# A change to a kernel

A Trainium2 kernel in raw Bass. Each change is traced through the code before it is run; then its result is given, and at the end why.

## The inputs

From the reference program:

~~~python
kernel_name = 'mk_gnn_preln_d4_gnn_r32_960b0e'
~~~

The reference program's inputs, by name, type and shape:

~~~text
x: float32 [3125, 64]
src: int32 [50000]
dst: int32 [50000]
edge_attr_32: float32 [50000, 32]
edge_type_16: int32 [50000]
edge_type_8: int32 [50000]
L0_gnn_weight: float32 [16, 64, 64]
L1_gnn_W_l: float32 [64, 64]
L1_gnn_b_l: float32 [64]
L1_gnn_W_r: float32 [64, 64]
L2_gnn_w1: float32 [160, 64]
L2_gnn_b1: float32 [64]
L2_gnn_w2: float32 [64, 64]
L2_gnn_b2: float32 [64]
L2_gnn_w3: float32 [128, 64]
L2_gnn_b3: float32 [64]
L2_gnn_w4: float32 [64, 64]
L2_gnn_b4: float32 [64]
L2_gnn_gamma: float32 [64]
L2_gnn_beta: float32 [64]
L3_gnn_rule_ids: int32 [4]
L3_gnn_W_r: float32 [8, 64, 64]
L3_gnn_Wq_w: float32 [64, 64]
L3_gnn_Wq_bias: float32 [64]
L3_gnn_Wk_w: float32 [192, 64]
L3_gnn_Wk_bias: float32 [64]
L3_gnn_rule_emb: float32 [32, 64]
L3_gnn_bias: float32 [64]
L3_gnn_ln_g: float32 [64]
L3_gnn_ln_b: float32 [64]
~~~

## The kernel

This version passes the check below. Parts that the changes do not touch are left out, as marked.

~~~python
import concourse.bass as bass
from concourse import mybir
from contextlib import ExitStack
P = 128
SG = 8
def network(nc, a, out, N, E):
    fp32, i32, bf16 = mybir.dt.float32, mybir.dt.int32, mybir.dt.bfloat16
    ALU, ACT = mybir.AluOpType, mybir.ActivationFunctionType
    AX = mybir.AxisListType.X
    PE_ = mybir.EngineType.PE
    SP_ = mybir.EngineType.SP
    D = a["x"].shape[1]
# ... lines 13 to 15 left out
    NR = a["L3_gnn_rule_ids"].shape[0]
    TE = -(-E // P)
    TN = -(-N // P)
    SLOTS = -(-(TE + TN - 1) // (2 * SG)) * 2 * SG
    G = SLOTS // SG
    SC = -(-SLOTS // P)
    NT = TN + 1
    assert NT % 2 == 0 and SLOTS - (TE + TN - 1) <= 1 and G % 2 == 0
    M = NT // 2
    C = NT * D
# ... lines 26 to 29 left out
    with ctx:
        def sb(name, shape, dt=fp32):
            return ctx.enter_context(nc.sbuf_tensor(name, shape, dt))
        def sem(name):
            return ctx.enter_context(nc.semaphore(name))
        def dram(name, shape, dt=fp32):
            return nc.dram_tensor(name, shape, dt, kind="Internal").ap()
        pack_d = dram("edge_pack", (TE, 4 * P), i32)
        dst_d = dram("dst_shifted", (TE + 1, P), i32)
        ea_d = dram("edge_attr_padded", (TE * P, ED))
        table0_d = dram("table0", (NT * P, R0 * D))
# ... lines 41 to 46 stand in the diff
        def early(rows_, shape, dt=fp32):
            n = 1
            for k in shape:
                n *= k
            x = flat[0:rows_, taken[0]:taken[0] + n]
            taken[0] += n
            assert taken[0] <= SLOTS * D
            if dt != fp32:
                x = x.bitcast(dt)
            if len(shape) == 1:
                return x
            names = "abcd"[:len(shape)]
            return x.rearrange(f"p ({' '.join(names)}) -> p {' '.join(names)}", **dict(zip(names, shape)))
        ident = sb("ident", [P, P])
# ... lines 61 to 66 stand in the diff
        zero_i = early(1, [P], i32)
        w0 = early(P, [R0, D])
# ... lines 69 to 73 left out
        w1c = early(P, [4, D])
# ... lines 75 to 91 left out
        def row(name):
            return rows[:, ROWS.index(name), :].unsqueeze(1).broadcast_to([P, NT, D])
# ... lines 94 to 105 left out
        drel = sb("drel", [P, SLOTS])
        idx0 = early(P, [SLOTS], i32)
        idx1 = early(P, [SLOTS], i32)
        idx3 = sb("idx3", [P, SLOTS], i32)
        seg_start = sb("seg_start", [P, SC, P])
        seg_end = sb("seg_end", [P, SC, P])
# ... lines 112 to 134 stand in the diff
        msg = sb("msg", [P, 2, SG, D])
        stage = early(P, [4, R0 * D])
        base = sb("base", [P, SC * P])
        rule_e = sb("rule_e", [P, SC * P, NR])
        pack = early(P, [SC, 4, P], i32)
# ... lines 140 to 145 stand in the diff
        tp = [ps[:, 2048:2560], ps[:, 2560:3072]]
        eb = [ps[:, 3072:3584], ps[:, 3584:4096]]
        def rows_in(t, q):
            return t.rearrange("p a b -> p (a b)")[:, q * SC * P:(q + 1) * SC * P].rearrange("p (c k) -> p c k", c=SC)
        keep_s, keep_e, open_s, open_e, f1, f2, f3 = [rows_in(t[:, :, :], q) for t, q in ((u, 0), (u, 1), (u, 2), (v, 0), (v, 1), (v, 2), (hT, 0))]
        prob = oh[:, :, :, :].rearrange("p b s k -> p (b s k)").rearrange("p (r c k) -> p r c k", r=NR, c=SC)
# ... lines 152 to 158 stand in the diff
        carry_col = sb("carry_col", [P, SC, NR])
        def products(x, w=D):
            return x.rearrange("p (q y) -> p q y", q=2)[:, :, 0:M * w].rearrange("p q (m d) -> p q m d", d=w)
        def by_parity(t):
            return t.rearrange("p (m q) d -> p q m d", q=2)
        def row2(name):
            return rows[:, ROWS.index(name), :].unsqueeze(1).unsqueeze(1).broadcast_to([P, 2, M, D])
        def tiles(x):
            return x[:, 0:C].rearrange("p (t d) -> p t d", t=NT)
        S = {}
        def s(name):
            if name not in S:
                S[name] = sem(name)
# ... lines 172 to 181 stand in the diff
            n = [nc.snap(word & ((1 << NBITS) - 1), min_val=0, max_val=NT - 1)]
            for j in range(SG - 1):
                n.append(nc.snap(n[-1] + ((word >> (NBITS + j)) & 1), min_val=0, max_val=NT - 1))
            return n
        def tables(eng, l, half):
            for b in range(4):
                half(l, 0, b, l == 0)
            with eng.Fori(1, NT // 4) as it:
                for b in range(4):
# ... lines 191 to 206 stand in the diff
        WEIGHTS = []
        def weight(dst, src):
# ... lines 209 to 231 left out
        def _(sp):
# ... lines 233 to 247 left out
            for d, w in WEIGHTS:
                sp.dma_start(d, w).then_inc(s("weights"), 16)
            sp.dma_start(ea_d[0:E, :].rearrange("(p k) d -> p (k d)", p=16), a["edge_attr_32"].rearrange("(p k) d -> p (k d)", p=16)).then_inc(s("ea_scratch"), 16)
            sp.dma_start(ea_d[E:TE * P, :].rearrange("n d -> (n d)").unsqueeze(0), zeros[0:1, :].unsqueeze(1).broadcast_to([1, (TE * P - E) * ED // 512, 512])).then_inc(s("ea_scratch"), 16)
            def table_out(l, n, b, table):
                sp.wait_ge(s("tabA"), NT * l + n + 1)
                sp.wait_ge(s("tabB"), NT * l + n + 1)
                sp.dma_start(table[bass.ds(n * P, P), :], stage[:, b, :]).then_inc(tab[b], 16)
            def tables_out(l, table):
                with sp.Fori(0, NT // 4) as it:
                    for b in range(4):
                        table_out(l, 4 * it + b, b, table)
# ... lines 260 to 280 stand in the diff
            sp.wait_ge(s("stored"), 32)
        @block.gpsimd
# ... lines 283 to 288 stand in the diff
                                    pattern=[[-1, P]], channel_multiplier=1).then_inc(s("const"), 1)
            pool.wait_ge(s("init"), INIT)
            dflat = dst_d.rearrange("t k -> (t k)")
            pool.dma_start(dflat[0:1].unsqueeze(0), fill_i[0:1, 0:1]).then_inc(s("scratch_fill"), 16)
            pool.dma_start(dflat[E + 1:(TE + 1) * P].unsqueeze(0), fill_i[0:1, 0:(TE + 1) * P - E - 1]).then_inc(s("scratch_fill"), 16)
# ... lines 294 to 296 left out
            for c in range(SC):
                n = min(P, SLOTS - c * P)
                at_ = bass.IndirectOffsetOnAxis(ap=slot_ti[0:n, c:c + 1], axis=0)
                nc.gpsimd.indirect_dma_start(pack[0:n, c, :, :].rearrange("p a k -> p (a k)"), None, pack_d[:, :], at_).then_inc(s("packed"), 16)
                nc.gpsimd.indirect_dma_start(dprev[0:n, c, :], None, dst_d[:, :], at_).then_inc(s("packed"), 16)
                nc.gpsimd.indirect_dma_start(dnext[0:n, c, :], None, dst_d[:, :], at_, element_offset=2).then_inc(s("packed"), 16)
# ... lines 303 to 325 stand in the diff
            chain = [0]
            def link(ins):
                chain[0] += 1
                ins.then_inc(s("dve"), 1)
                dve.wait_ge(s("dve"), chain[0])
# ... lines 331 to 334 left out
            V.memset(xs[:, TN - 1:NT, :], 0.0).then_inc(s("init"), 1)
            V.memset(w1c[:], 0.0).then_inc(s("init"), 1)
            V.memset(pack[:, SC - 1, :, :], 0).then_inc(s("init"), 1)
            V.memset(dprev[:, SC - 1, :], 0).then_inc(s("init"), 1)
            V.memset(dnext[:, SC - 1, :], 0).then_inc(s("init"), 1)
            V.memset(dst_rows[:, SC - 1, :], 0).then_inc(s("init"), 1)
# ... lines 341 to 347 stand in the diff
            V.tensor_tensor(reach[:], reach[:], slot_t[:], ALU.add).then_inc(s("reach"), 1)
            dve.wait_ge(s("reach_row"), 1)
# ... lines 350 to 354 left out
            V.tensor_scalar(slot_n128[:], slot_n[:], float(P), None, ALU.mult).then_inc(s("slot_t"), 1)
# ... lines 356 to 365 left out
            src_, dst_, t16, t8 = (pack[:, :, j, :] for j in range(4))
            link(V.scalar_tensor_tensor(work[0], src_, float(R0), t16, ALU.mult, ALU.add))
            link(V.tensor_copy(work[1], src_))
# ... lines 369 to 375 stand in the diff
            for seg, other in ((seg_start, dprev), (seg_end, dnext)):
# ... lines 377 to 381 left out
            dve.sem_inc(s("tables_made"), 1)
# ... lines 383 to 385 left out
            dve.sem_inc(s("wT_sb"), 1)
            sums = [0]
# ... lines 388 to 416 stand in the diff
            def table_half(l, q, b, first=False):
# ... lines 418 to 421 left out
                if l == 0:
                    V.tensor_copy(stage[:, b, 0:512], acc[:, (b % 2) * 1024:(b % 2) * 1024 + 512]).then_inc(s("tabA"), 1)
                else:
                    V.tensor_tensor(stage[:, b, :].rearrange("p (r q d) -> p r q d", q=2, d=D)[:, :, 1, :],
# ... lines 426 to 439 stand in the diff
            link(V.tensor_scalar(rcnt[:], cnt[:], 1.0, None, ALU.max))
            link(V.reciprocal(rcnt[:], rcnt[:]))
# ... lines 442 to 487 stand in the diff
            dve.wait_ge(s("rel_ps"), 1)
            dve.wait_ge(s("rule_ps"), 1)
            V.tensor_copy(ruleT[:], aux[0:D, 512:512 + NR]).then_inc(s("rule_sb"), 1)
            link(V.tensor_scalar(rel_key[:], aux[:, 0:R3 * D].rearrange("p (r d) -> p r d", r=R3), 1.0 / D, None, ALU.mult))
            link(V.tensor_tensor(rel_key[:], rel_key[:], rows[:, ROWS.index("L3_gnn_Wk_bias"), :].unsqueeze(1).broadcast_to([P, R3, D]), ALU.add))
# ... lines 493 to 525 stand in the diff
            def run_column(t, k):
# ... lines 527 to 600 left out
            V.tensor_scalar(f1[:], f1[:], 1.0 / NR, None, ALU.mult).then_inc(s("sm"), 1)
            dve.wait_ge(s("sm_ps"), steps[0] + 1)
            link(V.tensor_copy(base[:], aux[:, 0:L]))
# ... lines 604 to 627 stand in the diff
                A.activation(std[:], var[:], ACT.Sqrt).then_inc(s("std"), 1)
            def take_transposed(dest):
                for m in range(0, M, 4):
                    n = min(4, M - m)
                    act.wait_ge(s("T_ps"), moved[0] + 1)
                    A.copy(dest[:, m:m + n, :], tp[moved[0] % 2][:, 0:n * P].rearrange("p (m k) -> p m k", m=n)).then_inc(s("T_sb"), 1)
                    moved[0] += 1
            def table_half(l, q, b, first=False):
# ... lines 636 to 639 left out
                if l == 0:
                    A.copy(stage[:, b, 512:1024], acc[:, (b % 2) * 1024 + 512:(b % 2) * 1024 + 1024]).then_inc(s("tabB"), 1)
# ... lines 642 to 651 stand in the diff
            root()
# ... lines 653 to 688 stand in the diff
        @block.tensor
        def _(pe):
            T = nc.tensor
# ... lines 692 to 698 stand in the diff
            last.then_inc(s("reach_row"), 1)
            pe.wait_ge(s("slot_t"), 1)
            for c in range(SC):
                last = T.transpose(aux[0:1, 512 + c * P:512 + (c + 1) * P], slot_n[:, c:c + 1], ident[:])
            last.then_inc(s("rows_ps"), 1)
            pe.wait_ge(s("work"), 1)
            for j in range(4):
                for c in range(SC):
                    last = T.transpose(aux[:, 512 * j + c * P:512 * j + (c + 1) * P], work[j][:, c, :], ident[:])
                last.then_inc(s("work_T"), 1)
# ... lines 709 to 712 left out
            def node_transposes(src, signal, count):
                pe.wait_ge(s(signal), count)
                for m in range(0, M, 4):
                    if moved[0] >= 2:
                        pe.wait_ge(s("T_sb"), moved[0] - 1)
                    for j in range(m, min(M, m + 4)):
                        last = T.transpose(tp[moved[0] % 2][:, (j - m) * P:(j - m + 1) * P], src[:, 2 * j:2 * j + 2, :].rearrange("p t d -> p (t d)"), ident[:])
# ... lines 720 to 731 left out
            def table_ps(l, n):
# ... lines 733 to 737 left out
                at_ = (n % 2) * 1024
                if l == 0:
                    for r in range(2):
                        last = T.matmul(acc[:, at_ + 512 * r:at_ + 512 * r + 512], lhs, w0[hf].rearrange("p r d -> p (r d)")[:, 512 * r:512 * r + 512], start=True, stop=True)
                else:
                    T.matmul(acc[:, at_:at_ + 512], lhs, wr3[hf].rearrange("p r d -> p (r d)"), start=True, stop=True)
                    last = T.matmul(acc[:, at_ + 512:at_ + 512 + D], lhs, wk1[hf], start=True, stop=True)
                last.then_inc(s("tab_ps"), 1)
# ... lines 746 to 748 left out
            def sum_into_nodes(b, n, rows_, counts=False):
                for j in range(SG):
                    last = T.matmul(acc[:, bass.ds(n[j] * D, D)], oh[:, b, j, :], rows_[:, j, :], start=False, stop=True, skip_group_check=True)
                    if counts:
# ... lines 753 to 774 stand in the diff
                table_ps(0, n)
# ... lines 776 to 786 left out
            node_products((acc, D, [(hT, w1ab[:, 0, :])]), (aux, D, [(hT, w1ab[:, 1, :])]))
# ... lines 788 to 830 stand in the diff
            node_products((acc, D, [(hT, w3[:, 0, :]), (uT, w3[:, 1, :])]))
# ... lines 832 to 835 left out
            for r in range(R3):
                last = T.matmul(aux[:, r * D:(r + 1) * D], rel_sum[0:D, r:r + 1].broadcast_to([D, P]), wk2[:], start=True, stop=True)
            last.then_inc(s("rel_ps"), 1)
            pe.wait_ge(s("rule_rows"), 16)
            T.matmul(aux[0:D, 512:512 + NR], rule_rows[:], ident[0:NR, 0:NR], start=True, stop=True).then_inc(s("rule_ps"), 1)
            pe.wait_ge(s("rule_sb"), 1)
            T.matmul(aux[:, 1024:1024 + NR], wk3[:].rearrange("p q d -> p (q d)"), ruleT[:], start=True, stop=True).then_inc(s("rule_ps"), 1)
# ... lines 843 to 846 left out
            pe.wait_ge(s("qn"), 3)
            for n in range(NT):
# ... lines 849 to 872 stand in the diff
                    T.transpose(acc[:, r * SC * P + c * P:r * SC * P + (c + 1) * P], rule_e[:, c * P:(c + 1) * P, r], ident[:])
                for e in range(2):
                    at_ = 512 + e * SC * P + c * P
                    last = T.transpose(aux[0:NR, at_:at_ + P], row_keep[:, e, c, :], ident[:])
            last.then_inc(s("sm_ps"), 1)
            for j, n in enumerate((1, 1, NR, NR)):
                pe.wait_ge(s("sm"), 2 * j + 2)
                for c in range(SC):
                    last = T.transpose(aux[0:n, 512 + c * P:512 + (c + 1) * P], row_end[:, c, 0:n], ident[:])
                last.then_inc(s("sm_ps"), 1)
                pe.wait_ge(s("sm"), 2 * j + 3)
                for c in range(SC):
                    at_ = c * P + j % 2
                    last = T.matmul(aux[:, 1024 + c * NR:1024 + (c + 1) * NR], carry[:, at_:at_ + P], ident[0:NR, 0:NR], start=True, stop=True)
                last.then_inc(s("sm_ps"), 1)
            pe.wait_ge(s("sm"), 10)
            for c in range(SC):
                last = T.transpose(aux[:, c * P:(c + 1) * P], f1[:, c, :], ident[:])
            last.then_inc(s("sm_ps"), 1)
            clear_sums()
            with pe.Fori(0, G // 2) as it:
# ... lines 894 to 900 stand in the diff
       "L2_gnn_w1", "L2_gnn_b1", "L2_gnn_w2", "L2_gnn_b2", "L2_gnn_w3", "L2_gnn_b3", "L2_gnn_w4", "L2_gnn_b4", "L2_gnn_gamma", "L2_gnn_beta",
       "L3_gnn_rule_ids", "L3_gnn_W_r", "L3_gnn_Wq_w", "L3_gnn_Wq_bias", "L3_gnn_Wk_w", "L3_gnn_Wk_bias", "L3_gnn_rule_emb", "L3_gnn_bias",
# ... lines 903 to 914 left out
~~~

## The check

Each version is built for the chip and then run in the instruction-level simulator with its race detector on. The run must end, and the outputs must be finite and agree with the reference within bounds. A version can fail by a data race, a semaphore race, a deadlock, NaN or inf, wrong values, a read of memory that it has not written, or a refusal by the build. The simulator fills memory that was never written with NaN and refuses most reads of bytes that still belong to an earlier tile.

## Change 1, to the kernel above

~~~diff
--- before.py
+++ after.py
@@ -41,6 +41,7 @@
         table1_d = dram("table1", (NT * P, D))
         table2_d = dram("table2", (NT * P, D))
         table3_d = dram("table3", (NT * P, R3 * 2 * D))
+        drel_d = dram("slot_node", (SLOTS, P), bf16)
         values = sb("values", [P, SLOTS, D])
         flat = values[:, :, :].rearrange("p s d -> p (s d)")
         taken = [0]
@@ -61,6 +62,8 @@
         ident_h = sb("ident_h", [P, P], bf16)
         iota_n = sb("iota_n", [P, P])
         iota_slot = sb("iota_slot", [P, SC])
+        iota_p = sb("iota_p", [P, 1])
+        carry_room = sb("carry_room", [P, 3 * SC * P])
         zeros = sb("zeros", [P, 512])
         ones = sb("ones", [P, 1])
         fill_i = early(1, [2 * P], i32)
@@ -112,23 +115,24 @@
         valid = sb("valid", [P, SC, P])
         xs = sb("xs", [P, NT, D])
         h = sb("h", [P, NT, D])
-        u = sb("u", [P, NT, D])
-        v = sb("v", [P, NT, D])
+        uvT = sb("uvT", [P, 3 * C])
+        u = uvT[:, 0:C].rearrange("p (t d) -> p t d", d=D)
+        v = uvT[:, C:2 * C].rearrange("p (t d) -> p t d", d=D)
+        hT = uvT[:, 2 * C:3 * C].rearrange("p (m k) -> p m k", k=P)
         mean = sb("mean", [P, NT])
         var = sb("var", [P, NT])
         std = sb("std", [P, NT])
         cnt = sb("cnt", [P, NT])
         rcnt = sb("rcnt", [P, NT])
-        hT = sb("hT", [P, M, P])
         uT = early(P, [M, P])
         qn = sb("qn", [P, 3, NT, D + NR], bf16)
-        idx_ring = sb("idx_ring", [P, 2, SG], i32)
-        got = sb("got", [P, 2, SG, 2 * D])
-        got1 = [got[:, b, :, :].rearrange("p s d -> p (s d)")[:, 0:SG * D].rearrange("p (s d) -> p s d", s=SG) for b in range(2)]
+        RING = 4
+        got1 = early(P, [RING, SG, D])
+        got3 = uvT[:, 0:RING * SG * 2 * D].rearrange("p (b s d) -> p b s d", b=RING, s=SG)
         oh = sb("oh", [P, 2, SG, P])
         oh_bytes = sb("oh_bytes", [P, 2 * SG * P])
         half = SG * P
-        ohb = oh_bytes[:, 0:half].bitcast(bf16).rearrange("p (b s k) -> p b s k", b=2, s=SG)
+        drow = oh_bytes[:, 0:half].bitcast(bf16).rearrange("p (b s k) -> p b s k", b=2, s=SG)
         ohT = oh_bytes[:, half:2 * half].bitcast(bf16).rearrange("p (b s k) -> p b s k", b=2, s=SG)
         ea = early(P, [2, SG * ED])
         eaT = early(P, [2, 2, P])
@@ -140,6 +144,7 @@
         dprev = early(P, [SC, P], i32)
         dnext = early(P, [SC, P], i32)
         work = [early(P, [SC, P]) for _ in range(4)]
+        drel_rows = early(P, [SC, P // 2]).bitcast(bf16)
         ps = ctx.enter_context(nc.psum_tensor("ps", [P, 4096], fp32))
         acc = ps[:, 0:2048]
         aux = ps[:, 2048:4096]
@@ -152,7 +157,7 @@
         total = oh_bytes[:, :].rearrange("p (r c k) -> p r c k", r=NR, c=SC)
         row_keep = sb("row_keep", [P, 2, SC, NR])
         row_end = sb("row_end", [P, SC, NR])
-        idle = got[:, :, :, :].rearrange("p b s d -> p (b s d)")
+        idle = carry_room[:, :]
         carry_keep = idle[0:NR, 0:2 * SC * P].rearrange("r (e l) -> r e l", e=2)
         carry_pen = idle[0:1, 2 * SC * P:3 * SC * P]
         carry = msg[:, :, :, :].rearrange("p b s d -> p (b s d)")[0:NR, 0:SC * P + 1]
@@ -172,10 +177,13 @@
             return S[name]
         for name in ("init", "const", "scratch", "x_in", "weights", "dst_in", "dve"):
             s(name)
-        gat = [s("gathered0"), s("gathered1")]
+        gat = [s(f"gathered{b}") for b in range(RING)]
+        drows = [s("drow_in0"), s("drow_in1")]
         eas = [s("ea_in0"), s("ea_in1")]
         tab = [s(f"table_out{b}") for b in range(4)]
         INIT = 11
+        NB = G // RING
+        assert G % RING == 0
         def slot_tiles(engine, g):
             word = nc.values_load(n_row[0:1, bass.ds(g, 1)], engines=[engine], min_val=0, max_val=(1 << (NBITS + SG - 1)) - 1,
                                   skip_runtime_bounds_check_because="counted on the chip from the destinations")
@@ -191,16 +199,14 @@
                     half(l, it, b)
             for n in range(NT // 4 * 4, NT):
                 half(l, n // 4, n % 4)
-        def skewed(eng, before, after):
-            before(0, 0)
-            with eng.Fori(0, G // 2 - 1) as it:
-                before(it, 1)
-                after(it, 0)
-                before(it + 1, 0)
-                after(it, 1)
-            before(G // 2 - 1, 1)
-            after(G // 2 - 1, 0)
-            after(G // 2 - 1, 1)
+        def groups(eng, step):
+            with eng.Fori(0, NB - 1) as it:
+                for b in range(RING):
+                    step(RING * it + b, b, G)
+            for b in range(RING):
+                step(RING * (NB - 1) + b, b, RING - b)
+        def landed(eng, l, g, b):
+            eng.wait_ge(gat[b], (l * NB + 1) * PER + (g - b) * (PER // RING))
         NW = 0
         block = ctx.enter_context(nc.Block())
         PER = SG * 16
@@ -260,21 +266,33 @@
                 for n in range(NT // 4 * 4, NT):
                     table_out(l, n, n % 4, table)
             tables_out(0, table0_d)
-            for l, (src_, table) in enumerate(((h, table1_d), (u, table2_d))):
+            sp.wait_ge(s("work"), 1)
+            sp.dma_start(drel_d[0:(SC - 1) * P, :].rearrange("(c p) k -> p c k", p=P), drel_rows[:, 0:SC - 1, :]).then_inc(s("drel_out"), 16)
+            sp.dma_start(drel_d[(SC - 1) * P:SLOTS, :], drel_rows[0:SLOTS - (SC - 1) * P, SC - 1, :]).then_inc(s("drel_out"), 16)
+            sp.wait_ge(s("drel_out"), 32)
+            for l, (src_, table) in enumerate(((h[:], table1_d), (u, table2_d))):
                 sp.wait_ge(s("plain_table"), l + 1)
-                sp.dma_start(table.rearrange("(t p) d -> p t d", p=P), src_[:]).then_inc(s("plain_table_out"), 16)
+                sp.dma_start(table.rearrange("(t p) d -> p t d", p=P), src_).then_inc(s("plain_table_out"), 16)
             def ea_in(g, b):
                 n = slot_tiles(SP_, g)
                 t = [nc.snap(g * SG + j - n[j], min_val=0, max_val=TE - 1) for j in range(SG)]
                 sp.wait_ge(s("eaT_ps"), g + 1)
                 for j in range(SG):
                     sp.dma_start(ea[:, b, j * ED:(j + 1) * ED], ea_d[bass.ds(t[j] * P, P), :]).then_inc(eas[b], 16)
+            def drow_in(k, g, b):
+                sp.wait_ge(s("ohT"), k * G + g + 1)
+                sp.dma_start(drow[:, b], drel_d[bass.ds(g * SG, SG), :].rearrange("t k -> (t k)").unsqueeze(0).broadcast_to([P, SG * P])
+                             .rearrange("p (s k) -> p s k", s=SG)).then_inc(drows[b], 16)
             sp.wait_ge(s("ea_scratch"), 32)
             sp.wait_ge(s("n_row"), 1)
             with sp.Fori(0, G // 2) as it:
                 for b in range(2):
+                    drow_in(0, 2 * it + b, b)
                     ea_in(2 * it + b, b)
             tables_out(1, table3_d)
+            with sp.Fori(0, G // 2) as it:
+                for b in range(2):
+                    drow_in(1, 2 * it + b, b)
             sp.wait_ge(s("x_done"), 1)
             sp.dma_start(out[0:(TN - 1) * P, :].rearrange("(t p) d -> p t d", p=P), xs[:, 0:TN - 1, :]).then_inc(s("stored"), 16)
             sp.dma_start(out[(TN - 1) * P:N, :], xs[0:NLAST, TN - 1, :]).then_inc(s("stored"), 16)
@@ -283,6 +301,7 @@
         def _(pool):
             nc.gpsimd.iota(iota_n[:], pattern=[[1, P]], base=0, channel_multiplier=0, allow_small_or_imprecise_dtypes=True).then_inc(s("const"), 1)
             nc.gpsimd.iota(iota_slot[:], pattern=[[P, SC]], base=0, channel_multiplier=1, allow_small_or_imprecise_dtypes=True).then_inc(s("const"), 1)
+            nc.gpsimd.iota(iota_p[:], pattern=[[1, 1]], base=0, channel_multiplier=1, allow_small_or_imprecise_dtypes=True).then_inc(s("const"), 1)
             nc.gpsimd.memset(ident[:], 0.0).then_inc(s("ident0"), 1)
             pool.wait_ge(s("ident0"), 1)
             nc.gpsimd.affine_select(out=ident[:], in_=ident[:], compare_op=ALU.not_equal, fill=1.0, base=0,
@@ -303,23 +322,31 @@
             pool.wait_ge(s("weights"), NW)
             nc.gpsimd.indirect_dma_start(rule_rows[:], None, a["L3_gnn_rule_emb"][:, :],
                                          bass.IndirectOffsetOnAxis(ap=rule_ids[:, 0:1], axis=0)).then_inc(s("rule_rows"), 16)
-            def gather(l, table, dest):
-                with pool.Fori(0, G // 2) as it:
-                    for b in range(2):
-                        pool.wait_ge(s("idx"), l * G + 2 * it + b + 1)
-                        pool.sem_inc(s("gathers_begun"), 1)
-                        for j in range(SG):
-                            nc.gpsimd.indirect_dma_start(dest(b, j), None, table, bass.IndirectOffsetOnAxis(ap=idx_ring[:, b, j:j + 1], axis=0)).then_inc(gat[b], 16)
+            def gather(l, g, table, dest, idx):
+                b = g % RING
+                for j in range(SG):
+                    at_ = bass.IndirectOffsetOnAxis(ap=idx[:, g * SG + j:g * SG + j + 1], axis=0)
+                    nc.gpsimd.indirect_dma_start(dest[:, b, j, :], None, table, at_).then_inc(gat[b], 16)
+            pool.wait_ge(s("tables_made"), 1)
             for b in range(4):
                 pool.wait_ge(tab[b], 16 * len(range(b, NT, 4)))
-            gather(0, table0_d.rearrange("n (r d) -> (n r) d", d=D), lambda b, j: got1[b][:, j, :])
-            pool.wait_ge(s("plain_table_out"), 16)
-            gather(1, table1_d[:, :], lambda b, j: got1[b][:, j, :])
-            pool.wait_ge(s("plain_table_out"), 32)
-            gather(2, table2_d[:, :], lambda b, j: got1[b][:, j, :])
+            for g in range(G):
+                if g >= RING:
+                    pool.wait_ge(s("used"), g - RING + 3)
+                gather(0, g, table0_d.rearrange("n (r d) -> (n r) d", d=D), got1, idx0)
+            for l, table in ((1, table1_d), (2, table2_d)):
+                pool.wait_ge(s("plain_table_out"), 16 * l)
+                for g in range(G):
+                    if g >= RING:
+                        pool.wait_ge(s("used"), l * G + g - RING + 3)
+                    gather(l, g, table[:, :], got1, idx1)
             for b in range(4):
                 pool.wait_ge(tab[b], 32 * len(range(b, NT, 4)))
-            gather(3, table3_d.rearrange("n (r d) -> (n r) d", d=2 * D), lambda b, j: got[:, b, j, :])
+            for g in range(G):
+                if g >= RING:
+                    pool.wait_ge(s("scored"), g - RING + 3)
+                    pool.wait_ge(s("values"), g - RING + 1)
+                gather(3, g, table3_d.rearrange("n (r d) -> (n r) d", d=2 * D), got3, idx3)
         @block.vector
         def _(dve):
             V = nc.vector
@@ -341,7 +368,7 @@
             V.memset(base[:, SLOTS:], 0.0).then_inc(s("init"), 1)
             link(V.memset(rule_e[:, SLOTS:, :], 0.0))
             dve.wait_ge(s("dst_in"), 32)
-            dve.wait_ge(s("const"), 3)
+            dve.wait_ge(s("const"), 4)
             link(V.tensor_scalar(reach_i[:], dst_rows[:, :, P - 1], 7, None, ALU.arith_shift_right))
             link(V.tensor_tensor(reach[:], reach_i[:], iota_slot[:], ALU.add))
             link(V.tensor_scalar(slot_t[:], iota_slot[:], float(TE - 1), 1e6, ALU.is_ge, ALU.mult))
@@ -369,7 +396,7 @@
             link(V.scalar_tensor_tensor(work[2], src_, float(R3), t8, ALU.mult, ALU.add))
             for c in range(SC):
                 link(V.tensor_scalar(work[3][:, c, :], dst_[:, c, :], slot_n128[:, c:c + 1], None, ALU.subtract))
-            dve.sem_inc(s("work"), 1)
+            V.tensor_copy(drel_rows, work[3]).then_inc(s("work"), 1)
             link(V.tensor_scalar(valid[:], work[3], 0.0, None, ALU.is_ge))
             link(V.tensor_scalar(seg_start[:], work[3], float(P - 1), None, ALU.is_le))
             link(V.tensor_tensor(valid[:], valid[:], seg_start[:], ALU.mult))
@@ -388,29 +415,27 @@
             def normed(x, name=None):
                 link(V.tensor_reduce(mean[:], x, AX, ALU.add))
                 link(V.tensor_scalar(mean[:], mean[:], 1.0 / D, None, ALU.mult))
-                link(V.tensor_tensor(v[:], x, mean[:].unsqueeze(2).broadcast_to([P, NT, D]), ALU.subtract))
-                link(V.tensor_tensor(u[:], v[:], v[:], ALU.mult))
-                link(V.tensor_reduce(var[:], u[:], AX, ALU.add))
+                link(V.tensor_tensor(v, x, mean[:].unsqueeze(2).broadcast_to([P, NT, D]), ALU.subtract))
+                link(V.tensor_tensor(u, v, v, ALU.mult))
+                link(V.tensor_reduce(var[:], u, AX, ALU.add))
                 V.tensor_scalar(var[:], var[:], 1.0 / D, EPS, ALU.mult, ALU.add).then_inc(s("var"), 1)
                 sums[0] += 1
                 dve.wait_ge(s("std"), sums[0])
                 link(V.reciprocal(std[:], std[:]))
             def pre_norm():
                 normed(xs[:])
-                V.scalar_tensor_tensor(h[:], v[:], 0.0, std[:].unsqueeze(2).broadcast_to([P, NT, D]), ALU.max, ALU.mult).then_inc(s("h"), 1)
-            def build_onehots(l, g, b):
-                dests = [ohb] * (l in (2, 3)) + [oh] * (l != 3)
-                for dest in dests:
-                    last = V.tensor_tensor(dest[:, b], iota_n[:].unsqueeze(1).broadcast_to([P, SG, P]),
-                                           drel[:, bass.ds(g * SG, SG)].unsqueeze(2).broadcast_to([P, SG, P]), ALU.is_equal)
-                last.then_inc(s("oh"), 1)
+                V.scalar_tensor_tensor(h[:], v, 0.0, std[:].unsqueeze(2).broadcast_to([P, NT, D]), ALU.max, ALU.mult).then_inc(s("h"), 1)
+            def onehots(g, b):
+                V.tensor_tensor(oh[:, b], iota_n[:].unsqueeze(1).broadcast_to([P, SG, P]),
+                                drel[:, bass.ds(g * SG, SG)].unsqueeze(2).broadcast_to([P, SG, P]), ALU.is_equal).then_inc(s("oh"), 1)
+            def onehots_T(k, g, b):
+                dve.wait_ge(drows[b], (k * G // 2 + 1) * 16 + (g - b) * 8)
+                V.tensor_scalar(ohT[:, b], drow[:, b], iota_p[:, 0:1], None, ALU.is_equal).then_inc(s("ohT"), 1)
             def three_parts(x, rest, cols, signal):
                 link(V.tensor_copy(qn[:, 0, :, cols], x))
                 link(V.tensor_tensor(rest, x, qn[:, 0, :, cols], ALU.subtract))
                 link(V.tensor_copy(qn[:, 1, :, cols], rest))
                 V.tensor_tensor(qn[:, 2, :, cols], rest, qn[:, 1, :, cols], ALU.subtract).then_inc(s(signal), 1)
-            def stage_indices(idx, g, b):
-                V.tensor_copy(idx_ring[:, b, :], idx[:, bass.ds(g * SG, SG)]).then_inc(s("idx"), 1)
             dve.wait_ge(s("x_in"), 32)
             pre_norm()
             evens = [0]
@@ -426,14 +451,14 @@
                                     acc[:, (b % 2) * 1024 + 512:(b % 2) * 1024 + 512 + D].unsqueeze(1).broadcast_to([P, R3, D]),
                                     rel_key[:], ALU.add).then_inc(s("tabA"), 1)
             tables(dve, 0, table_half)
-            def simple_loop(l, idx):
+            def simple_loop(l):
                 with dve.Fori(0, G // 2) as it:
                     for b in range(2):
                         g = 2 * it + b
                         dve.wait_ge(s("used"), l * G + g + 1)
-                        stage_indices(idx, g, b)
-                        build_onehots(l, g, b)
-            simple_loop(0, idx0)
+                        onehots(g, b)
+            dve.sem_inc(s("ohT"), 2)
+            simple_loop(0)
             dve.wait_ge(s("used"), 2 + G)
             link(V.tensor_tensor(xs[:], xs[:], tiles(acc), ALU.add))
             link(V.tensor_copy(cnt[:], acc[:, C:C + NT]))
@@ -442,46 +467,49 @@
             pre_norm()
             dve.wait_ge(s("h"), 2)
             dve.sem_inc(s("plain_table"), 1)
-            simple_loop(1, idx1)
+            simple_loop(1)
             dve.wait_ge(s("used"), 2 + 2 * G)
-            V.tensor_tensor(u[:], tiles(acc), rcnt[:].unsqueeze(2).broadcast_to([P, NT, D]), ALU.mult).then_inc(s("u"), 1)
+            V.tensor_tensor(u, tiles(acc), rcnt[:].unsqueeze(2).broadcast_to([P, NT, D]), ALU.mult).then_inc(s("u"), 1)
             dve.wait_ge(s("node_mm"), 1 * M)
-            link(V.tensor_tensor(by_parity(u[:]), products(acc), row2("L1_gnn_b_l"), ALU.add))
-            V.tensor_scalar(v[:], u[:], 0.0, None, ALU.min).then_inc(s("elu_in"), 1)
-            link(V.scalar_tensor_tensor(u[:], u[:], 0.0, xs[:], ALU.max, ALU.add))
+            link(V.tensor_tensor(by_parity(u), products(acc), row2("L1_gnn_b_l"), ALU.add))
+            V.tensor_scalar(v, u, 0.0, None, ALU.min).then_inc(s("elu_in"), 1)
+            link(V.scalar_tensor_tensor(u, u, 0.0, xs[:], ALU.max, ALU.add))
             dve.wait_ge(s("elu_exp"), 1)
-            link(V.scalar_tensor_tensor(xs[:], v[:], -1.0, u[:], ALU.add, ALU.add))
+            link(V.scalar_tensor_tensor(xs[:], v, -1.0, u, ALU.add, ALU.add))
             pre_norm()
             dve.wait_ge(s("node_mm"), 2 * M)
-            V.tensor_copy(by_parity(u[:]), products(acc)).then_inc(s("plain_table"), 1)
-            link(V.tensor_tensor(by_parity(v[:]), products(aux), row2("L2_gnn_b1"), ALU.add))
-            three_parts(v[:], v[:], slice(0, D), "qn")
-            def before2(k, b):
-                g = 2 * k + b
+            V.tensor_copy(by_parity(u), products(acc)).then_inc(s("plain_table"), 1)
+            link(V.tensor_tensor(by_parity(v), products(aux), row2("L2_gnn_b1"), ALU.add))
+            three_parts(v, v, slice(0, D), "qn")
+            def before2(g, b):
+                dve.wait_ge(s("eb_ps"), g + 1)
+                onehots_T(0, g, b)
                 dve.wait_ge(s("used"), 2 * G + g + 1)
-                stage_indices(idx1, g, b)
-                build_onehots(2, g, b)
-            def after2(k, b):
-                g = 2 * k + b
-                dve.wait_ge(s("eb_ps"), g + 1)
-                dve.wait_ge(gat[b], 2 * (G // 2) * PER + (k + 1) * PER)
-                V.tensor_tensor(got1[b], eb[b].rearrange("p (s d) -> p s d", s=SG), got1[b], ALU.add).then_inc(s("edge_sum"), 1)
-            skewed(dve, before2, after2)
+                onehots(g, b)
+            def step2(g, b, left):
+                if left > 1:
+                    before2(g + 1, (b + 1) % 2)
+                dve.wait_ge(s("eb_ps"), g + 3)
+                landed(dve, 2, g, b)
+                V.tensor_tensor(got1[:, b], eb[b % 2].rearrange("p (s d) -> p s d", s=SG), got1[:, b], ALU.add).then_inc(s("edge_sum"), 1)
+            dve.sem_inc(s("edge_sum"), 1)
+            before2(0, 0)
+            groups(dve, step2)
             dve.wait_ge(s("used"), 2 + 3 * G)
-            V.tensor_copy(u[:], tiles(acc)).then_inc(s("u"), 1)
+            V.tensor_copy(u, tiles(acc)).then_inc(s("u"), 1)
             dve.wait_ge(s("node_mm"), 3 * M)
-            link(V.tensor_tensor(v[:], cnt[:].unsqueeze(2).broadcast_to([P, NT, D]), row("L2_gnn_b2"), ALU.mult))
-            V.tensor_tensor(by_parity(u[:]), by_parity(v[:]), products(acc), ALU.add).then_inc(s("u"), 1)
+            link(V.tensor_tensor(v, cnt[:].unsqueeze(2).broadcast_to([P, NT, D]), row("L2_gnn_b2"), ALU.mult))
+            V.tensor_tensor(by_parity(u), by_parity(v), products(acc), ALU.add).then_inc(s("u"), 1)
             dve.wait_ge(s("node_mm"), 4 * M)
-            V.tensor_tensor(by_parity(v[:]), products(acc), row2("L2_gnn_b3"), ALU.add).then_inc(s("silu_in"), 1)
+            V.tensor_tensor(by_parity(v), products(acc), row2("L2_gnn_b3"), ALU.add).then_inc(s("silu_in"), 1)
             dve.wait_ge(s("node_mm"), 5 * M)
             link(V.tensor_tensor(by_parity(h[:]), by_parity(h[:]), products(acc), ALU.add))
             link(V.tensor_tensor(h[:], h[:], row("L2_gnn_b4"), ALU.add))
             normed(h[:])
-            link(V.tensor_tensor(v[:], v[:], std[:].unsqueeze(2).broadcast_to([P, NT, D]), ALU.mult))
-            link(V.tensor_tensor(v[:], v[:], row("L2_gnn_gamma"), ALU.mult))
-            link(V.tensor_tensor(v[:], v[:], row("L2_gnn_beta"), ALU.add))
-            link(V.tensor_tensor(xs[:], xs[:], v[:], ALU.add))
+            link(V.tensor_tensor(v, v, std[:].unsqueeze(2).broadcast_to([P, NT, D]), ALU.mult))
+            link(V.tensor_tensor(v, v, row("L2_gnn_gamma"), ALU.mult))
+            link(V.tensor_tensor(v, v, row("L2_gnn_beta"), ALU.add))
+            link(V.tensor_tensor(xs[:], xs[:], v, ALU.add))
             pre_norm()
             dve.wait_ge(s("weights"), NW)
             V.tensor_reduce(rel_sum[:], wr3[:], AX, ALU.add).then_inc(s("rel_sum"), 1)
@@ -493,33 +521,32 @@
             dve.wait_ge(s("rule_ps"), 2)
             V.tensor_copy(key_rule[:], aux[:, 1024:1024 + NR]).then_inc(s("rule_sb"), 1)
             dve.wait_ge(s("node_mm"), 6 * M)
-            link(V.tensor_tensor(by_parity(u[:]), products(acc), row2("L3_gnn_Wq_bias"), ALU.add))
+            link(V.tensor_tensor(by_parity(u), products(acc), row2("L3_gnn_Wq_bias"), ALU.add))
             dve.sem_inc(s("u"), 1)
-            three_parts(u[:], v[:], slice(0, D), "qn")
+            three_parts(u, v, slice(0, D), "qn")
             dve.wait_ge(s("node_mm"), 7 * M)
             dve.wait_ge(s("qn"), 2)
             link(V.tensor_copy(by_parity(v[:, :, 0:NR]), products(acc, NR)))
             three_parts(v[:, :, 0:NR], v[:, :, 0:NR], slice(D, D + NR), "qn")
             tables(dve, 1, table_half)
-            def before3(k, b):
-                g = 2 * k + b
-                dve.wait_ge(s("values"), g + 1)
-                dve.wait_ge(s("scored"), g + 1)
-                dve.wait_ge(s("used"), 3 * G + g + 1)
-                stage_indices(idx3, g, b)
-                build_onehots(3, g, b)
-            def after3(k, b):
-                g = 2 * k + b
+            def before3(g, b):
                 dve.wait_ge(s("qr_ps"), g + 1)
-                dve.wait_ge(gat[b], 3 * (G // 2) * PER + (k + 1) * PER)
+                onehots_T(1, g, b)
+            def step3(g, b, left):
+                if left > 1:
+                    before3(g + 1, (b + 1) % 2)
+                dve.wait_ge(s("qr_ps"), g + 3)
+                landed(dve, 3, g, b)
                 for q in range(2):
-                    qr = acc[:, (2 * b + q) * 512:(2 * b + q) * 512 + 4 * (D + NR)].rearrange("p (s d) -> p s d", s=4)
+                    qr = acc[:, (2 * (b % 2) + q) * 512:(2 * (b % 2) + q) * 512 + 4 * (D + NR)].rearrange("p (s d) -> p s d", s=4)
                     V.tensor_copy(rule_e[:, bass.ds(g * SG + 4 * q, 4), :], qr[:, :, D:D + NR])
-                    V.tensor_tensor(msg[:, b, 4 * q:4 * q + 4, :], qr[:, :, 0:D], got[:, b, 4 * q:4 * q + 4, D:2 * D], ALU.mult).then_inc(s("prod"), 1)
+                    V.tensor_tensor(msg[:, b % 2, 4 * q:4 * q + 4, :], qr[:, :, 0:D], got3[:, b, 4 * q:4 * q + 4, D:2 * D], ALU.mult).then_inc(s("prod"), 1)
                 dve.wait_ge(s("prod"), 2 * (g + 1))
-                V.tensor_reduce(base[:, bass.ds(g * SG, SG)], msg[:, b], AX, ALU.add).then_inc(s("scored"), 1)
+                V.tensor_reduce(base[:, bass.ds(g * SG, SG)], msg[:, b % 2], AX, ALU.add).then_inc(s("scored"), 1)
             dve.sem_inc(s("scored"), 2)
-            skewed(dve, before3, after3)
+            before3(0, 0)
+            groups(dve, step3)
+            dve.wait_ge(s("values"), G)
             flat3 = lambda t: t.rearrange("p c k -> p (c k)")
             L = SC * P
             BIG = 1e38
@@ -604,24 +631,21 @@
             with dve.Fori(0, G // 2) as it:
                 for b in range(2):
                     g = 2 * it + b
-                    dve.wait_ge(s("used"), 4 * G + g + 1)
-                    build_onehots(4, g, b)
+                    dve.wait_ge(s("used"), 3 * G + g + 1)
+                    onehots(g, b)
                     V.tensor_tensor(msg[:, b], values[:, bass.ds(g * SG, SG), :],
                                     base[:, bass.ds(g * SG, SG)].unsqueeze(2).broadcast_to([P, SG, D]), ALU.mult).then_inc(s("weighed"), 1)
-            dve.wait_ge(s("used"), 2 + 5 * G)
+            dve.wait_ge(s("used"), 2 + 4 * G)
             link(V.tensor_tensor(h[:], tiles(acc), row("L3_gnn_bias"), ALU.add))
             normed(h[:])
-            link(V.tensor_tensor(v[:], v[:], std[:].unsqueeze(2).broadcast_to([P, NT, D]), ALU.mult))
-            link(V.tensor_tensor(v[:], v[:], row("L3_gnn_ln_g"), ALU.mult))
-            link(V.tensor_tensor(v[:], v[:], row("L3_gnn_ln_b"), ALU.add))
-            V.scalar_tensor_tensor(xs[:], v[:], 0.0, xs[:], ALU.max, ALU.add).then_inc(s("x_done"), 1)
+            link(V.tensor_tensor(v, v, std[:].unsqueeze(2).broadcast_to([P, NT, D]), ALU.mult))
+            link(V.tensor_tensor(v, v, row("L3_gnn_ln_g"), ALU.mult))
+            link(V.tensor_tensor(v, v, row("L3_gnn_ln_b"), ALU.add))
+            V.scalar_tensor_tensor(xs[:], v, 0.0, xs[:], ALU.max, ALU.add).then_inc(s("x_done"), 1)
         @block.scalar
         def _(act):
             A = nc.scalar
             roots, moved = [0], [0]
-            act.sem_inc(s("ohT_sb"), 2)
-            act.sem_inc(s("eaT_sb"), 1)
-            act.sem_inc(s("values"), 2)
             def root():
                 roots[0] += 1
                 act.wait_ge(s("var"), roots[0])
@@ -642,10 +666,6 @@
                 else:
                     A.copy(stage[:, b, :].rearrange("p (r q d) -> p r q d", q=2, d=D)[:, :, 0, :],
                            acc[:, (b % 2) * 1024:(b % 2) * 1024 + 512].rearrange("p (r d) -> p r d", d=D)).then_inc(s("tabB"), 1)
-            def onehots_T(l, g, b):
-                for q in range(2):
-                    act.wait_ge(s("ohT_ps"), 2 * ((l - 2) * G + g) + q + 1)
-                    A.copy(ohT[:, b, 4 * q:4 * q + 4, :], tp[q].bitcast(bf16)[:, 0:4 * P].rearrange("p (s k) -> p s k", s=4)).then_inc(s("ohT_sb"), 1)
             root()
             take_transposed(hT)
             tables(act, 0, table_half)
@@ -653,36 +673,36 @@
             take_transposed(hT)
             take_transposed(uT)
             act.wait_ge(s("elu_in"), 1)
-            A.activation(v[:], v[:], ACT.Exp).then_inc(s("elu_exp"), 1)
+            A.activation(v, v, ACT.Exp).then_inc(s("elu_exp"), 1)
             root()
             take_transposed(hT)
-            def before2(k, b):
-                g = 2 * k + b
-                onehots_T(2, g, b)
+            def take_ea(g, b):
                 act.wait_ge(s("eaT_ps"), g + 3)
-                A.copy(eaT[:, b], tp[0][:, 0:2 * P].rearrange("p (q k) -> p q k", q=2)).then_inc(s("eaT_sb"), 1)
-            def after2(k, b):
-                g = 2 * k + b
-                act.wait_ge(s("edge_sum"), g + 1)
-                A.activation(msg[:, b], got1[b], ACT.Silu).then_inc(s("silu"), 1)
-            skewed(act, before2, after2)
+                act.wait_ge(s("eb_ps"), g + 1)
+                A.copy(eaT[:, b % 2], tp[b % 2][:, 0:2 * P].rearrange("p (q k) -> p q k", q=2)).then_inc(s("eaT_sb"), 1)
+            def step2(g, b, left):
+                if left > 2:
+                    take_ea(g + 2, b)
+                act.wait_ge(s("edge_sum"), g + 2)
+                act.wait_ge(s("used"), 2 * G + g + 1)
+                A.activation(msg[:, b % 2], got1[:, b], ACT.Silu).then_inc(s("silu"), 1)
+            take_ea(0, 0)
+            take_ea(1, 1)
+            groups(act, step2)
             take_transposed(uT)
             take_transposed(uT)
             act.wait_ge(s("silu_in"), 1)
-            A.activation(u[:], v[:], ACT.Silu).then_inc(s("u"), 1)
+            A.activation(u, v, ACT.Silu).then_inc(s("u"), 1)
             take_transposed(uT)
             root()
             root()
             take_transposed(hT)
             take_transposed(uT)
             tables(act, 1, table_half)
-            def before3(k, b):
-                onehots_T(3, 2 * k + b, b)
-            def after3(k, b):
-                g = 2 * k + b
-                act.wait_ge(gat[b], 3 * (G // 2) * PER + (k + 1) * PER)
-                A.copy(values[:, bass.ds(g * SG, SG), :], got[:, b, :, 0:D]).then_inc(s("values"), 1)
-            skewed(act, before3, after3)
+            def step3(g, b, left):
+                landed(act, 3, g, b)
+                A.copy(values[:, bass.ds(g * SG, SG), :], got3[:, b, :, 0:D]).then_inc(s("values"), 1)
+            groups(act, step3)
             act.wait_ge(s("exp_in"), 1)
             A.activation(prob, prob, ACT.Exp, scale=float(D) ** -0.5).then_inc(s("exp_out"), 1)
             root()
@@ -692,7 +712,9 @@
             moved, mms = [0], [0]
             pe.sem_inc(s("used"), 2)
             pe.sem_inc(s("eaT_ps"), 2)
-            pe.wait_ge(s("const"), 3)
+            pe.sem_inc(s("eb_ps"), 2)
+            pe.sem_inc(s("qr_ps"), 2)
+            pe.wait_ge(s("const"), 4)
             pe.wait_ge(s("reach"), 1)
             for c in range(SC):
                 last = T.matmul(aux[:, c * P:(c + 1) * P], reach[:, c:c + 1].broadcast_to([P, P]), ident[:], start=True, stop=True)
@@ -753,22 +775,12 @@
                         last = T.matmul(acc[:, bass.ds(n[j] + C, 1)], oh[:, b, j, :], ones[:], start=False, stop=True, skip_group_check=True)
                 last.then_inc(s("used"), 1)
             def gathered_sums(l):
-                with pe.Fori(0, G // 2) as it:
-                    for b in range(2):
-                        g = 2 * it + b
-                        n = slot_tiles(PE_, g)
-                        pe.wait_ge(s("oh"), l * G + g + 1)
-                        pe.wait_ge(gat[b], l * (G // 2) * PER + (it + 1) * PER)
-                        sum_into_nodes(b, n, got1[b], counts=(l == 0))
-            def onehots_T(l, g, b):
-                pe.wait_ge(s("oh"), l * G + g + 1)
-                if l == 2:
-                    pe.wait_ge(s("eaT_sb"), g + 1)
-                for q in range(2):
-                    pe.wait_ge(s("ohT_sb"), 2 * ((l - 2) * G + g) + q + 1)
-                    for j in range(4):
-                        last = T.transpose(tp[q].bitcast(bf16)[:, j * P:(j + 1) * P], ohb[:, b, 4 * q + j, :], ident_h[:])
-                    last.then_inc(s("ohT_ps"), 1)
+                def step(g, b, left):
+                    n = slot_tiles(PE_, g)
+                    pe.wait_ge(s("oh"), l * G + g + 1)
+                    landed(pe, l, g, b)
+                    sum_into_nodes(b % 2, n, got1[:, b], counts=(l == 0))
+                groups(pe, step)
             pe.wait_ge(s("wT_sb"), 1)
             node_transposes(h, "h", 1)
             for n in range(NT):
@@ -788,43 +800,36 @@
             pe.wait_ge(s("plain_table"), 2)
             pe.wait_ge(s("qn"), 1)
             clear_sums()
-            def before2(k, b):
-                g = 2 * k + b
-                onehots_T(2, g, b)
-                pe.wait_ge(eas[b], (k + 1) * PER)
-                pe.wait_ge(s("ohT_sb"), 2 * g + 3)
+            def ea_T(g, b):
+                pe.wait_ge(eas[b % 2], PER + (g - b % 2) * (PER // 2))
                 for q in range(2):
-                    last = T.transpose(tp[0][:, q * P:(q + 1) * P], ea[:, b, q * P:(q + 1) * P], ident[:])
+                    last = T.transpose(tp[b % 2][:, q * P:(q + 1) * P], ea[:, b % 2, q * P:(q + 1) * P], ident[:])
                 last.then_inc(s("eaT_ps"), 1)
-            def scatter2(k, b):
-                g = 2 * k + b
+            def edges2(g, b):
                 n = slot_tiles(PE_, g)
-                pe.wait_ge(s("silu"), g + 1)
-                sum_into_nodes(b, n, msg[:, b])
-            def edges2(k, b):
-                g = 2 * k + b
-                n = slot_tiles(PE_, g)
-                pe.wait_ge(s("ohT_sb"), 2 * (g + 1) + 2)
-                pe.wait_ge(s("eaT_sb"), g + 2)
+                pe.wait_ge(s("ohT"), g + 3)
+                pe.wait_ge(s("eaT_sb"), g + 1)
                 for q in range(2):
-                    T.matmul(eb[b][:, 256 * q:256 * q + 256], eaT[:, b, q, :], w1c.rearrange("p s d -> p (s d)"), start=True, stop=False, skip_group_check=True)
+                    T.matmul(eb[b % 2][:, 256 * q:256 * q + 256], eaT[:, b % 2, q, :], w1c.rearrange("p s d -> p (s d)"), start=True, stop=False, skip_group_check=True)
                     for j in range(4 * q, 4 * q + 4):
                         for part in range(3):
-                            last = T.matmul(eb[b][:, j * D:(j + 1) * D], ohT[:, b, j, :], qn[:, part, bass.ds(n[j], 1), 0:D].rearrange("p t d -> p (t d)"), start=False, stop=True, skip_group_check=True)
+                            last = T.matmul(eb[b % 2][:, j * D:(j + 1) * D], ohT[:, b % 2, j, :], qn[:, part, bass.ds(n[j], 1), 0:D].rearrange("p t d -> p (t d)"), start=False, stop=True, skip_group_check=True)
                 last.then_inc(s("eb_ps"), 1)
-            before2(0, 0)
+            def step2(g, b, left):
+                if left > 2:
+                    pe.wait_ge(s("eaT_sb"), g + 1)
+                    ea_T(g + 2, b + 2)
+                if left > 1:
+                    pe.wait_ge(s("edge_sum"), g + 1)
+                    edges2(g + 1, b + 1)
+                n = slot_tiles(PE_, g)
+                pe.wait_ge(s("oh"), 2 * G + g + 1)
+                pe.wait_ge(s("silu"), g + 1)
+                sum_into_nodes(b % 2, n, msg[:, b % 2])
+            ea_T(0, 0)
+            ea_T(1, 1)
             edges2(0, 0)
-            with pe.Fori(0, G // 2 - 1) as it:
-                before2(it, 1)
-                scatter2(it, 0)
-                edges2(it, 1)
-                before2(it + 1, 0)
-                scatter2(it, 1)
-                edges2(it + 1, 0)
-            before2(G // 2 - 1, 1)
-            scatter2(G // 2 - 1, 0)
-            edges2(G // 2 - 1, 1)
-            scatter2(G // 2 - 1, 1)
+            groups(pe, step2)
             node_transposes(u, "u", 2)
             node_products((acc, D, [(uT, w2)]))
             node_transposes(u, "u", 3)
@@ -849,24 +854,20 @@
                 table_ps(1, n)
             pe.wait_ge(s("tabA"), 2 * NT)
             pe.wait_ge(s("tabB"), 2 * NT)
-            with pe.Fori(0, G // 2) as it:
-                for b in range(2):
-                    g = 2 * it + b
-                    onehots_T(3, g, b)
-                    n = slot_tiles(PE_, g)
-                    pe.wait_ge(s("scored"), g + 1)
-                    pe.wait_ge(s("values"), g + 1)
-                    for q in range(2):
-                        pe.wait_ge(s("ohT_sb"), 2 * (G + g) + q + 3)
-                        for j in range(4):
-                            at_ = (2 * b + q) * 512 + j * (D + NR)
-                            for part in range(3):
-                                last = T.matmul(acc[:, at_:at_ + D + NR], ohT[:, b, 4 * q + j, :], qn[:, part, bass.ds(n[4 * q + j], 1), :].rearrange("p t d -> p (t d)"),
-                                                start=(part == 0), stop=(part == 2))
-                    last.then_inc(s("qr_ps"), 1)
-                    pe.sem_inc(s("used"), 1)
+            def step3(g, b, left):
+                n = slot_tiles(PE_, g)
+                pe.wait_ge(s("scored"), g + 1)
+                pe.wait_ge(s("ohT"), G + g + 3)
+                for q in range(2):
+                    for j in range(4):
+                        at_ = (2 * (b % 2) + q) * 512 + j * (D + NR)
+                        for part in range(3):
+                            last = T.matmul(acc[:, at_:at_ + D + NR], ohT[:, b % 2, 4 * q + j, :], qn[:, part, bass.ds(n[4 * q + j], 1), :].rearrange("p t d -> p (t d)"),
+                                            start=(part == 0), stop=(part == 2))
+                last.then_inc(s("qr_ps"), 1)
+            groups(pe, step3)
             pe.wait_ge(s("sm"), 1)
-            pe.wait_ge(s("values"), 2 + G)
+            pe.wait_ge(s("values"), G)
             for c in range(SC):
                 T.transpose(aux[:, c * P:(c + 1) * P], base[:, c * P:(c + 1) * P], ident[:])
                 for r in range(NR):
@@ -894,7 +895,7 @@
                 for b in range(2):
                     g = 2 * it + b
                     n = slot_tiles(PE_, g)
-                    pe.wait_ge(s("oh"), 4 * G + g + 1)
+                    pe.wait_ge(s("oh"), 3 * G + g + 1)
                     pe.wait_ge(s("weighed"), g + 1)
                     sum_into_nodes(b, n, msg[:, b])
 INS = ["x", "src", "dst", "edge_attr_32", "edge_type_16", "edge_type_8", "L0_gnn_weight", "L1_gnn_W_l", "L1_gnn_b_l", "L1_gnn_W_r",
~~~

### Trace

1. Hunks in order.
 - DRAM `drel_d` (bf16) is new; `iota_p` and `carry_room` are new SBUF.
 - `u`, `v`, `hT` become views of `uvT`. `got` and `idx_ring` go. `got1` becomes a four-slot `early` buffer, `got3` aliases `uvT`, and `ohb` becomes `drow`.
 - `drel_rows` is `early`; `idle` moves to `carry_room`.
 - `gat` has four semaphores, `drows` is new, and `groups`/`landed` replace `skewed`.
 - SP writes `drel_d` and loads `drow`.
 - Pool adds one iota and unrolls its gathers.
 - DVE builds `ohT` itself.
 - ACT and PE lose the bf16 transposes; the counts on `used`, `oh`, `eb_ps`, `qr_ps`, `edge_sum` and `values` move.

2. Constants. `const` now has iota_n, iota_slot, iota_p and the affine select: 4, matching both `wait_ge(s("const"), 4)`. No init memset is added in the diff, so INIT 11 stands.

3. Space. `got` (2048 floats) and `idx_ring` (16) leave. `carry_room` (3·SC·P) and `iota_p` arrive, and `uvT` equals the three former tensors. `total` and `prob` need NR·SC = 16. The PSUM offsets `512 * j + c * P` fit SC = 4, where `carry_room` is 1536, so SBUF shrinks. `early` gains 2048 + 64·SC under its own assert. `got3` needs 4096 floats of 3·C. With SC = 4, three row arrays in `u` need C ≥ 1536, so 3·C ≥ 4608 and it fits. G % 4 is not worked out here.

4. One-hot data. `V.tensor_copy(drel_rows, work[3]).then_inc(s("work"), 1)` follows linked writes. Offsets 0..127 are exact in bf16; others remain negative or at least 128. `drel_rows[p,c,:]` goes to row c·P+p, all SLOTS rows, and SP waits `drel_out` 32 before any read. `ohT[p,s,k] = (drow == iota_p)` is node by edge, as the removed transpose gave. The pointer scalar is [P,1] fp32, which VectorE takes.

5. Drow ring. DVE adds 2 to `ohT`. `drow_in(0,g)` waits g+1: at g=0 and 1 the seeds serve; at g=2 it needs 3, which is onehots_T(0) finished. With k=1, g=0 it needs G+1, which is group G−2 finished. The DVE wait for g=5, b=1, k=0 is 16+32=48, the third load into slot 1. Each slot has one load in flight, so no sum mixes loads.

6. Gather ring, layers 0 to 2. `landed` gives (l·NB+1)·128+(g−b)·32. At l=1, g=6, b=2 this is (NB+2)·128, the right batch. Refilling group g waits `used` ≥ l·G+g−1, which is 2 + l·G + (g−3), so scatter g−4 has finished. Does the next layer's first quartet overwrite unread rows? `plain_table_out` comes after `used` 2+G or 2+2G, so no. Layer 2 scatters `msg`, but scatter g waits `silu`, which follows the read of `got1`.

7. Direct index reads. Pool now reads `idx0`, `idx1`, `idx3` itself after `tables_made`. That increment follows the conversion code, whose copies stand in lines left out. The printed neighbours use `link`, which waits for completion; nothing printed shows an unfinished copy.

8. Layer 2 start. PE seeds `eb_ps` with 2 and `eaT_ps` with 2. It runs ea_T(0), ea_T(1), then edges2(0), needing ohT 3 and eaT_sb 1. DVE before2(0) needs eb_ps 1 and used 2G+1, both met; ACT take_ea(0) needs eaT_ps 3 and eb_ps 1. Step 0 on PE: eaT_sb 1, ea_T(2), edge_sum 1 (seed), edges2(1) with ohT 4, then scatter 0. DVE step 0 builds group 1, waits eb_ps 3, and adds.

9. Could step g form a cycle? DVE before2(g+1) waits eb_ps g+2 (edges2(g−1)) and used 2G+g+2 (scatter g−1). Scatter g−1 follows edges2(g), which needs edge_sum g from DVE step g−2, and silu g−1 from DVE step g−1. ACT's earlier take_ea(g+1) needs ea_T(g+1), which PE issues first in step g−1; its SP load waits behind drow g+1, needing onehots_T(g−1). All lie earlier, so it advances. In the tail, `left` is 4,3,2,1: no group past G−1 is named.

10. PSUM in layer 2. ea_T(g+2) rewrites `tp[b % 2]` after `eaT_sb` g+1, so take_ea(g) has read it. edges2(g+1) rewrites `eb` after edge_sum g+1, meaning DVE's read of g−1 finished. `eaT` is refilled after eb_ps g'+1, meaning edges2(g'−2). The banks of `tp`, `eb` and `acc` are distinct, as the Trainium skill's PSUM page asks for concurrent engines. `msg` is rewritten at used 2G+g+1, after scatter g−2.

11. Does `got3` overwrite live u, v or hT? Pool waits both table stores on every `tab`. Those stores follow tabA and tabB, hence every table_ps matmul reading hT; PE enters that loop only at qn 3, after the last DVE read of v and PE's reads of u. The plain store from u was waited at 32.

12. Layer 3. PE waits scored g+1 (seed 2): at g=2 this is DVE group 0 finished with the acc pair. ohT G+g+3 is exactly onehots_T(1,g). DVE's next `ohT` write waits qr_ps g+2, PE group g−1. Gather g waits scored g−1 and values g−3, so both readers of group g−4 are done. `values` overwrites `early` memory only after landed(3), when stage, got1, ea and idx1 have no readers left. The softmax writes u, v and hT after `values` G; DVE's reads end at the prod waits, and hT's view f3 is covered by both.

13. Final counts. Layer 3 gives no `used` or `oh`; the last loop waits 3G+g+1 and ends at 2+4G, consistent with layers 0, 1, 2 and 4. PE's `values` G matches the dropped seed of 2.

14. Weighing. Slot handoffs, seeds and tails all agree by count. The riskiest new access is `got3` over `uvT`, closed by the full `tab` wait before gathering and by `dve.wait_ge(s("values"), G)` afterwards. What remains open is G % 4, the hidden index copies and registers in the unrolled bodies; none shows a fault in print. The forecast is a pass.

Verdict before the run: it passes the check (chance of passing: 75 in 100).

### Result

The version passed the check. It also gave the right result on a Trainium2 chip.

## Why change 1 passed

A near version failed with a data race:

~~~text
RaceCondition: Single-core race (core 0)
WRITE(uvT) without proper synchronization with prior op READ(uvT) which is Activation instruction #248, but this WRITE is only synchronized with Activation instructions through #247.
Prior Instruction I-7341 : ACT TensorCopy wait:S[gathered0]>=6656 out=[dt.float32@values_set+24576:[[26624, 128], [1, 512]]] in=[dt.float32@uvT_set:[[4992, 128], [128, 8], [1, 64]]]  update:S[values]++1
[cut]
~~~

From that version to this one:

~~~diff
--- before.py
+++ after.py
@@ -547,4 +547,5 @@
             before3(0, 0)
             groups(dve, step3)
+            dve.wait_ge(s("values"), G)
             flat3 = lambda t: t.rearrange("p c k -> p (c k)")
             L = SC * P
~~~

`got3` lies over `uvT`, and the softmax scratch `keep_s` to `f3` are views of `u`, `v` and `hT` in the same bytes. ACT copies the left half of each gathered group out with `A.copy(values[:, bass.ds(g * SG, SG), :], got3[:, b, :, 0:D])`. The change drops `before3`'s wait on `values`, so DVE's loop no longer waits for ACT directly, only through Pool's gathers. The ordering comes back in `dve.wait_ge(s("values"), G)` before the softmax code.

The near version lacks only that line. Its message gives `uvT` rows of 4992 and `values` rows of 26624, hence C = 1664, SLOTS = 416, G = 52, NB = 13. The unprotected read waits for 6656 = (3·13+1)·128 + 48·32 and writes at 24576 = 48·512, so it is the copy of group 48 in slot 0. DVE was covered only up to the ACT instruction before it. This fits Pool's `pool.wait_ge(s("values"), g - RING + 1)`: gather 51 waits for 48 copies, groups 0 to 47, and DVE waits for that gather. The last four groups were not covered by these waits.

The message is cut before the write's instruction; a softmax write by DVE is likely. The rule for this pair, that the overwrite must be synchronized with the earlier ACT read, is in the message. With `values` at 52, all copies are complete.

The trace in hindsight. Step 12 decided it: "The softmax writes u, v and hT after `values` G", and step 14 quotes the very line that the near version lacks. Step 3 left G % 4 open; the near message's sizes give 26624 / 64 = 416 slots and G = 52, which is divisible by 4, and the build accepted the assert. Step 7 rested on left-out lines for the index copies; the pass shows no race there. Step 14's doubt about registers in the unrolled bodies is settled by the build. The count of 11 in step 2 also rested on memsets partly left out; the run ended. The correct chip result is a separate observation.

To carry over. When a gather ring is laid over scratch that a later phase writes, check that the writing engine waits for the last copies of every other reader of the ring, since the ring's own refill waits leave the final RING groups uncovered.
